# A change to a kernel

A Trainium2 kernel in Tile for eight cores. Each change is traced through the code before it is run; then its result is given, and at the end why.

## The inputs

From the reference program:

~~~python
kernel_name = 'mk_adaln_attn_ffn_d1_seqx_r8_ec3b6a'
~~~

The reference program's inputs, by name, type and shape, before any split over the cores:

~~~text
x: bfloat16 [8, 128, 256]
cond_2048: bfloat16 [8, 256]
L0_cond_coupling: bfloat16 [256, 256]
L0_cond_bias: bfloat16 [256]
L0_attn_qkv: bfloat16 [256, 768]
L0_attn_o_proj: bfloat16 [256, 256]
L0_attn_gamma: bfloat16 [256]
L0_attn_beta: bfloat16 [256]
L0_cond2_Wq: bfloat16 [16, 128, 8]
L0_cond2_Wk: bfloat16 [16, 128, 8]
L0_cond2_Wv: bfloat16 [16, 128, 8]
L0_cond2_Wo: bfloat16 [128, 128]
L0_ffn_w_gate_up: bfloat16 [2048, 256]
L0_ffn_w_down: bfloat16 [256, 1024]
~~~

## The kernel

This version passes the check below.

~~~python
import numpy as np
import ml_dtypes
import concourse.bass as bass
import concourse.tile as tile
from concourse import mybir
F32 = mybir.dt.float32
BF16 = mybir.dt.bfloat16
ALU = mybir.AluOpType
ACT = mybir.ActivationFunctionType
AX = mybir.AxisListType
T = 128
N = 256
H = 0.01
EPS = 0.08
AL = 0.7
BE = 0.8
KP = H * EPS
DQMAX = 0.1
GA = (-0.9753, -0.5039, -0.2423, -0.1527, -0.2281, -0.1057, -0.1073, -0.306)
GS = (-0.3691, -0.9016, -0.9312, -1.0478)
G0 = 0.7904
QMAX = 17.0
CC = H**3 / 3.0
def _tables():
    x = KP * BE
    R = 1 - x + x**2 / 2 - x**3 / 6 + x**4 / 24
    w0 = (1 - R) / x
    ps = AL / BE
    t = np.arange(T)
    Rt = R**t
    S = np.zeros((T, T))
    for tp in range(1, T):
        S[0, tp] = w0 * R ** (tp - 1) / 2
        for j in range(1, tp):
            S[j, tp] = w0 * (R ** (tp - 1 - j) + R ** (tp - j)) / 2
        S[tp, tp] = w0 / 2
    I = np.eye(T)
    L1 = -KP * H * S
    L2 = (1 - x / 2) * L1 - (KP * H / 2) * I
    L4 = (1 - x) * L1 - KP * H * I
    L = np.stack([L1, L2, L4 + L1, -L1], axis=1)
    def hl(v):
        hi = v.astype(ml_dtypes.bfloat16).astype(np.float64)
        return hi, v - hi
    rows = np.zeros((6, 3, T))
    rows[0] = 1.0
    rows[1] = -1.0
    for v, f in enumerate((0.0, 0.5, 1.0)):
        uq = 1 - (1 - f * x) * Rt
        uo = -ps * uq
        rows[2, v], rows[3, v] = hl(uq)
        rows[4, v], rows[5, v] = hl(uo)
    rows = rows[[1, 2, 3, 0, 4, 5]]
    return rows.astype(ml_dtypes.bfloat16), L.astype(ml_dtypes.bfloat16)
def input_shard_spec():
    core = ("core_a", "core_b", "hbm")
    return {"x": (core, None, None), "cond_2048": (core, None)}
def kernel(tc, ins, outs):
    nc = tc.nc
    out = outs[0]
    V, S, G, PE = nc.vector, nc.scalar, nc.gpsimd, nc.tensor
    const_cm = tc.sbuf_pool(name="const", bufs=1)
    const = const_cm.__enter__()
    psum_cm = tc.psum_pool(name="psum", bufs=1)
    psum = psum_cm.__enter__()
    cnt = [0]
    def bank(shape, dt=F32, tag="sv", bufs=None):
        bufs = {"sv": 4, "pr": 3, "dm": 1}[tag]
        cnt[0] += 1
        w = 512 if dt == F32 else 1024
        t = psum.tile([128, w], dt, name=f"{tag}{cnt[0]}", tag=tag, bufs=bufs)
        n = int(np.prod(shape[1:]))
        v = t[0 : shape[0], 0:n]
        if len(shape) == 3:
            v = v.rearrange("p (a b) -> p a b", a=shape[1])
        return v
    def sb(shape, dt, name):
        return const.tile(shape, dt, name=name)
    rows_np, L_np = _tables()
    rows_d = nc.inline_tensor(rows_np, name="rows_tab")
    L_d = nc.inline_tensor(L_np, name="drift_tab")
    order = tc.manual_schedule()
    order.__enter__()
    rows = sb([128, N], BF16, "rows")
    xs = sb([128, N], BF16, "xs")
    q0r = sb([1, N], BF16, "q0r")
    CT = sb([128, 2, N], BF16, "CT")
    rtab = sb([128, 3, T], BF16, "rtab")
    L = sb([128, 4, T], BF16, "L")
    gb = sb([2, N], BF16, "gb")
    WT = sb([128, 6, N], BF16, "WT")
    Wop = sb([128, 2, N], BF16, "Wop")
    w2 = sb([128, 3, 8], BF16, "w2")
    Wo2 = sb([128, 128], BF16, "Wo2")
    hB = sb([128, N], BF16, "hB")
    WguT = sb([128, 2, 2048], BF16, "WguT")
    WdT = sb([128, 8, N], BF16, "WdT")
    cond = ins["cond_2048"]
    ident = sb([128, 128], BF16, "ident")
    S.preload_act_table_set("exp_and_others")
    ones = sb([128, 128], BF16, "ones")
    V.memset(rows[:], 1.0)
    V.memset(ones[:], 1.0)
    nc.scalar.dma_start_transpose(out=CT[:], in_=ins["L0_cond_coupling"][:, :])
    nc.sync.dma_start(out=q0r[:], in_=cond[0:1, :])
    nc.sync.dma_start(out=xs[:], in_=ins["x"][0])
    nc.sync.dma_start(out=rows[0:3, :], in_=cond[0:1, :].broadcast_to([3, N]))
    G.dma_start(out=rows[3:4, :], in_=ins["L0_cond_bias"][:].rearrange("(o n) -> o n", o=1))
    G.memset(rtab[:], 0.0)
    nc.sync.dma_start(out=rtab[0:6], in_=rows_d[:, :, :])
    nc.sync.dma_start(out=L[:], in_=L_d[:, :, :])
    nc.sync.dma_start_transpose(out=WT[:], in_=ins["L0_attn_qkv"][:, :])
    nc.sync.dma_start(out=gb[0:1, :], in_=ins["L0_attn_gamma"][:].rearrange("(o n) -> o n", o=1))
    nc.sync.dma_start(out=gb[1:2, :], in_=ins["L0_attn_beta"][:].rearrange("(o n) -> o n", o=1))
    nc.sync.dma_start(out=Wop[:], in_=ins["L0_attn_o_proj"][:, :].rearrange("(a p) m -> p a m", p=128))
    nc.sync.dma_start(out=w2[:, 0, :], in_=ins["L0_cond2_Wq"][1])
    nc.sync.dma_start(out=w2[:, 1, :], in_=ins["L0_cond2_Wk"][1])
    nc.sync.dma_start(out=w2[:, 2, :], in_=ins["L0_cond2_Wv"][1])
    nc.sync.dma_start(out=Wo2[:], in_=ins["L0_cond2_Wo"][:, :])
    nc.sync.dma_start(out=hB[:], in_=cond[0:1, :].broadcast_to([128, N]))
    nc.sync.dma_start_transpose(out=WguT[:], in_=ins["L0_ffn_w_gate_up"][:, :])
    nc.sync.dma_start_transpose(out=WdT[:], in_=ins["L0_ffn_w_down"][:, :])
    G.memset(ident[:], 0.0)
    G.affine_select(out=ident[:], in_=ident[:], compare_op=ALU.not_equal, fill=1.0,
                    base=0, pattern=[[-1, 128]], channel_multiplier=1)
    identn = sb([128, 128], BF16, "identn")
    cmask = sb([128, 128], BF16, "cmask")
    ident3 = sb([128, 128], BF16, "ident3")
    Pc = sb([128, 2, N], BF16, "Pc")
    onesN = sb([128, 128], BF16, "onesN")
    grate = sb([128, T], F32, "grate")
    for i, v in enumerate(GA):
        V.memset(grate[:, i * 16 : i * 16 + 16], H * v)
    gtab = sb([128, T], BF16, "gtab")
    G.memset(gtab[:], 0.0)
    G.memset(gtab[0:4, :], 1.0)
    for i, v in enumerate(GS):
        G.memset(gtab[0:3, i * 32 : i * 32 + 32], v / 3.0)
    hbias = sb([128, 1], F32, "hbias")
    V.memset(hbias[:], H)
    g0bias = sb([128, 1], F32, "g0bias")
    V.memset(g0bias[:], H * G0)
    epsb = sb([128, 1], F32, "epsb")
    V.memset(epsb[:], 1e-5)
    V.memset(onesN[:], 1.0 / N)
    V.memset(Pc[:], -1.0 / N)
    Pc3 = sb([128, 2, N], BF16, "Pc3")
    V.memset(Pc3[:], -H / (3.0 * N))
    for t in (identn, cmask, ident3):
        V.memset(t[:], 0.0)
    def diagonal(t, v):
        G.affine_select(out=t, in_=t, compare_op=ALU.not_equal, fill=v, base=0, pattern=[[-1, 128]], channel_multiplier=1)
    dm = [bank([128, 512], tag="dm")]
    def warm(n):
        for _ in range(n):
            PE.matmul(dm[0][:, 0:128], ones[:], ones[:], start=True, stop=True)
    warm(16)
    vT = sb([128, 2], F32, "vT")
    pv = bank([128, 2], tag="pr")
    for a in range(2):
        PE.matmul(pv[:, a : a + 1], q0r[:, a * 128 : a * 128 + 128], ones[0:1, 0:1], start=True, stop=True)
    def x_mm(ps, a, start=True, stop=False):
        PE.matmul(ps, xs[:, a * 128 : a * 128 + 128], ident[:], start=start, stop=stop)
    def row_mm(ps, a, v, start=False):
        PE.matmul(ps, rows[:, a * 128 : a * 128 + 128], rtab[:, v - 2, :], start=start, stop=False)
    warm(5)
    Qs = [sb([128, 2, T + 1], F32, f"Qit{i}") for i in range(2)]
    z = sb([128, 2 * T + 2], F32, "z")
    s0 = sb([128, 2], F32, "s0")
    th0 = sb([128, 2], BF16, "th0")
    A0 = sb([128, 2, T], F32, "Ast")
    S.activation(th0[:], pv, ACT.Tanh)
    S.activation(s0[:], pv, ACT.Abs)
    S.mul(Qs[0][:, :, 0:1], pv.rearrange("p (a o) -> p a o", o=1), 1.0 / H)
    for a in range(2):
        S.activation(A0[:, a, :], grate[:], ACT.Exp, scale=s0[:, a : a + 1], bias=g0bias[:])
    V.tensor_copy(vT[:], pv)
    q0 = vT[:].rearrange("p (a o) -> p a o", o=1)
    for Qt in Qs[1:]:
        G.tensor_scalar(out=Qt[:, :, 0:1], in0=q0, scalar1=1.0 / H, scalar2=0.0, op0=ALU.mult, op1=ALU.add)
    diagonal(identn[:], -1.0)
    diagonal(ident3[:], H / 3.0)
    G.affine_select(out=cmask[:], in_=cmask[:], compare_op=ALU.is_ge, fill=-1e30, base=0, pattern=[[-1, 128]], channel_multiplier=1)
    ps0 = [bank([128, T]) for _ in range(2)]
    for a in range(2):
        for k in range(2):
            PE.matmul(ps0[a], CT[:, k, a * 128 : a * 128 + 128], th0[:, k : k + 1].broadcast_to([128, T]), start=(k == 0), stop=False)
        PE.matmul(ps0[a], rows[:, a * 128 : a * 128 + 128], gtab[:], start=False, stop=False)
        x_mm(ps0[a], a, start=False, stop=True)
    for a in range(2):
        V.tensor_tensor_scan(out=Qs[0][:, a, 1:], data0=A0[:, a, :], data1=ps0[a],
                             initial=Qs[0][:, a, 0:1], op0=ALU.mult, op1=ALU.add)
    vg = sb([128, 2, 2], F32, "vg")
    M = sb([128, 2, N], BF16, "M")
    VOw = sb([128, 2, N], BF16, "VOw")
    vgb = sb([128, 2], BF16, "vgb")
    bB = sb([128, 2, 128], BF16, "bB")
    u = sb([128, 2, 128], BF16, "u")
    wqk = sb([8, 2, 128], BF16, "wqk")
    Gqk = sb([128, 128], BF16, "Gqk")
    WvR = sb([128, 16, 8], BF16, "WvR")
    WvT = sb([128, 128], BF16, "WvT")
    Wvs = sb([128, 128], BF16, "Wvs")
    Bm = sb([128, N], F32, "Bm")
    def p_gb():
        pg_ = bank([128, 2, 2], tag="pr")
        for a in range(2):
            PE.matmul(pg_[:, a, :], gb[0:2, a * 128 : a * 128 + 128], ident[0:2, 0:2], start=True, stop=True)
        def fin():
            S.copy(vg[:], pg_)
            S.copy(vgb[:], pg_[:, :, 1])
        return fin
    def p_m():
        pm = bank([128, 2, N], tag="dm")
        for a in range(2):
            for k in range(2):
                PE.matmul(pm[:, a, :], WT[:, k, a * 128 : a * 128 + 128], WT[:, 2 + k, :], start=(k == 0), stop=(k == 1))
        return [lambda a=a: S.mul(M[:, a, :], pm[:, a, :], 1.0 / 16.0) for a in range(2)]
    pvo_ = []
    def p_vo(a):
        if a == 0:
            pvo_.append(bank([128, 2, N], tag="pr"))
        for k in range(2):
            PE.matmul(pvo_[0][:, a, :], WT[:, 4 + k, a * 128 : a * 128 + 128], Wop[:, k, :], start=(k == 0), stop=(k == 1))
        return lambda: S.copy(VOw[:], pvo_[0])
    def p_u():
        pu = bank([128, 2], tag="pr")
        for m in range(2):
            for a in range(2):
                PE.matmul(pu[:, m : m + 1], M[:, a, m * 128 : m * 128 + 128], vgb[:, a : a + 1], start=(a == 0), stop=(a == 1))
        return lambda: V.tensor_copy(u[:], pu.rearrange("p (m o) -> p m o", o=1).broadcast_to([128, 2, 128]))
    def p_wqk():
        pt = bank([8, 2, 128], BF16, tag="pr")
        for i in range(2):
            PE.transpose(pt[:, i, :], w2[:, i, :], ident[:])
        return lambda: S.copy(wqk[:], pt)
    def p_g():
        pt = bank([128, 128], tag="pr")
        PE.matmul(pt, wqk[:, 0, :], wqk[:, 1, :], start=True, stop=True)
        return lambda: S.mul(Gqk[:], pt, 1.0 / (8.0**0.5))
    def p_wv():
        pt = bank([128, 128], BF16, tag="pr")
        PE.transpose(pt, WvR[:].rearrange("p g d -> p (g d)"), ident[:])
        return lambda: S.copy(WvT[:], pt)
    def p_wvs():
        pt = bank([128, 128], tag="pr")
        PE.matmul(pt, WvT[:], Wo2[:], start=True, stop=True)
        return lambda: S.copy(Wvs[:], pt)
    def p_bm():
        G.tensor_scalar(out=Bm[:], in0=hB[:], scalar1=-1.0, scalar2=1e30, op0=ALU.add, op1=ALU.mult)
    qT = {}
    def cast_T(Q, i):
        qb = sb([128, 2, T], BF16, f"qb{i}")
        G.tensor_copy(qb[:], Q[:, :, 0:T])
        return qb
    def pe_T(qb, i):
        pq = bank([128, 2, T], BF16, tag="pr")
        for a in range(2):
            PE.transpose(pq[:, a, :], qb[:, a, :], ident[:])
        qt = sb([128, 2, T], BF16, f"qT{i}")
        qT[i] = qt
        return lambda: S.copy(qt[:], pq)
    def drift_mm(ps, drift):
        for a in range(2):
            for i, l in drift:
                PE.matmul(ps[a], qT[i][:, a, :], L[:, l, :], start=False, stop=False)
    def pre(v):
        ps = [bank([128, T]) for _ in range(2)]
        for a in range(2):
            x_mm(ps[a], a)
            row_mm(ps[a], a, v)
        return ps
    def close_mm(ps, th, w, idm, between=lambda: None):
        for a in range(2):
            for k in range(2):
                PE.matmul(ps[a], CT[:, k, a * 128 : a * 128 + 128], th[:, k, :], start=False, stop=False)
            PE.matmul(ps[a], idm[:], w[:, a, :], start=False, stop=True)
            if a == 0:
                between()
    ps = pre(2)
    warm(8)
    pending = []
    Q, Qn = Qs
    Qa = [Q[:, a, 0:T] for a in range(2)]
    sp = sb([128, 2, T], F32, "spc")
    th = sb([128, 2, T], BF16, "thc")
    w = sb([128, 2, T], BF16, "wc")
    A = sb([128, 2, T], F32, "A")
    E = sb([128, 2, T], F32, "E")
    qb = sb([128, 2, T], BF16, "qb2")
    qT[2] = sb([128, 2, T], BF16, "qT2")
    pq = [bank([128, T], BF16, tag="pr") for _ in range(2)]
    S.activation(sp[:, 0, :], Qa[0], ACT.Square, scale=CC**0.5)
    S.activation(th[:, 0, :], Qa[0], ACT.Tanh, scale=H)
    S.activation(sp[:, 1, :], Qa[1], ACT.Square, scale=CC**0.5)
    S.activation(th[:, 1, :], Qa[1], ACT.Tanh, scale=H)
    G.tensor_copy(qb[:, 0, :], Qa[0])
    V.tensor_copy(qb[:, 1, :], Qa[1])
    for a in range(2):
        G.tensor_scalar(out=E[:, a, :], in0=sp[:, a, :], scalar1=-1.5, scalar2=1.0 + H / 2, op0=ALU.mult, op1=ALU.add)
    for a in range(2):
        diagonal(Pc[:, a, a * 128 : a * 128 + 128], 1.0 - 1.0 / N)
        diagonal(Pc3[:, a, a * 128 : a * 128 + 128], H / 3.0 * (1.0 - 1.0 / N))
    PE.transpose(pq[0], qb[:, 0, :], ident[:])
    PE.matmul(ps[0], CT[:, 0, 0:128], th[:, 0, :], start=False, stop=False)
    PE.transpose(pq[1], qb[:, 1, :], ident[:])
    PE.matmul(ps[1], CT[:, 0, 128:256], th[:, 0, :], start=False, stop=False)
    V.scalar_tensor_tensor(out=w[:, 0, :], in0=sp[:, 0, :], scalar=2.0, in1=Qa[0], op0=ALU.mult, op1=ALU.mult)
    V.tensor_copy(qT[2][:, 0, :], pq[0])
    V.scalar_tensor_tensor(out=w[:, 1, :], in0=sp[:, 1, :], scalar=2.0, in1=Qa[1], op0=ALU.mult, op1=ALU.mult)
    PE.matmul(ps[0], ident[:], w[:, 0, :], start=False, stop=False)
    S.copy(qT[2][:, 1, :], pq[1])
    for a in range(2):
        S.activation(A[:, a, :], sp[:, a, :], ACT.Exp, scale=-3.0, bias=hbias[:])
    PE.matmul(ps[0], qT[2][:, 0, :], L[:, 0, :], start=False, stop=False)
    for a in range(2):
        PE.matmul(ps[a], CT[:, 1, a * 128 : a * 128 + 128], th[:, 1, :], start=False, stop=(a == 0))
    PE.matmul(ps[1], qT[2][:, 1, :], L[:, 0, :], start=False, stop=False)
    PE.matmul(ps[1], ident[:], w[:, 1, :], start=False, stop=True)
    nps = pre(2)
    b = sb([128, 2, T], F32, "b")
    for a in range(2):
        V.tensor_mul(b[:, a, :], ps[a], E[:, a, :])
    for a in range(2):
        V.tensor_tensor_scan(out=Qn[:, a, 1:], data0=A[:, a, :], data1=b[:, a, :], initial=Qn[:, a, 0:1],
                             op0=ALU.mult, op1=ALU.add)
    ps = nps
    warm(8)
    pending = []
    Q = Qs[1]
    Qc = [Q[:, a, 0:T] for a in range(2)]
    Q1 = [Q[:, a, 1:] for a in range(2)]
    XA = sb([128, 2, T], F32, "XA")
    XB = sb([128, 2, T], F32, "XB")
    XC = sb([128, 2, T], F32, "XC")
    XD = sb([128, 2, T], F32, "XD")
    hQ = sb([128, 2, T], BF16, "hQ")
    Ar = sb([128, 2, T], F32, "Ar")
    qb = cast_T(Q, 3)
    Q3x = sb([128, 2, T], F32, "Q3x")
    G.tensor_scalar(out=Q3x[:], in0=Q[:, :, 1:], scalar1=3.0, scalar2=0.0, op0=ALU.mult, op1=ALU.add)
    G.tensor_tensor(out=XA[:], in0=Q3x[:], in1=Q[:, :, 0:T], op=ALU.add)
    Qa = Qc
    for k in range(4):
        sp = sb([128, 2, T], F32, f"sr{k}")
        th = sb([128, 2, T], BF16, f"tr{k}")
        w = sb([128, 2, T], BF16, f"wr{k}")
        S.activation(sp[:, 0, :], Qa[0], ACT.Square, scale=CC**0.5)
        if k == 0:
            for a in range(2):
                S.activation(th[:, a, :], Qa[a], ACT.Tanh, scale=H)
        else:
            S.activation(th[:], Qx[:], ACT.Tanh, scale=H)
        V.scalar_tensor_tensor(out=sp[:, 1, :], in0=Qa[1], scalar=CC, in1=Qa[1], op0=ALU.mult, op1=ALU.mult)
        for a in range(2):
            V.scalar_tensor_tensor(out=w[:, a, :], in0=sp[:, a, :], scalar=-H, in1=Qa[a], op0=ALU.add, op1=ALU.mult)
        if k == 0:
            drift_mm(ps, [(2, 0)])
        if k == 0:
            close_mm(ps, th, w, identn, lambda: pending.insert(0, pe_T(qb, 3)))
            sr0 = sp
            nps = pre(3)
            for e in pending:
                e()
            drift_mm(nps, [(3, 1)])
            pm0, pm1 = p_m()
            pm0()
            pending = [pm1, p_gb()]
        else:
            close_mm(ps, th, w, identn)
        if k == 1:
            nps = pre(3)
            for e in pending:
                e()
            drift_mm(nps, [(3, 1)])
            S.activation(Ar[:, 0, :], sr0[:, 0, :], ACT.Exp, scale=-3.0, bias=hbias[:])
            p_vo(0)
            pending = [p_vo(1)]
        elif k == 2:
            nps = pre(4)
            for e in pending:
                e()
            drift_mm(nps, [(3, 2), (2, 3)])
            pu_evac = p_u()
            pending = []
            dm[0] = bank([128, 512], tag="dm")
        if k < 3:
            Qx = sb([128, 2, T], F32, f"Q{k + 2}")
            for a in range(2):
                V.scalar_tensor_tensor(out=Qx[:, a, :], in0=ps[a], scalar=0.5 if k < 2 else 1.0, in1=Qc[a], op0=ALU.mult, op1=ALU.add)
            if k == 0:
                Q2 = Qx
                G.tensor_tensor(out=XB[:], in0=Q2[:], in1=XA[:], op=ALU.subtract)
            elif k == 1:
                Q3 = Qx
                Q3y = sb([128, 2, T], F32, "Q3y")
                G.tensor_scalar(out=Q3y[:], in0=Q3[:], scalar1=2.0, scalar2=0.0, op0=ALU.mult, op1=ALU.add)
                G.tensor_tensor(out=XC[:], in0=Q3y[:], in1=XB[:], op=ALU.add)
            else:
                Q4 = Qx
            Qa = [Qx[:, a, :] for a in range(2)]
            ps = nps
    S.activation(Ar[:, 1, :], sr0[:, 1, :], ACT.Exp, scale=-3.0, bias=hbias[:])
    S.preload_act_table_set("natural_log_exp_and_others")
    for a in range(2):
        G.tensor_tensor(out=XD[:, a, :], in0=Q4[:, a, :], in1=XC[:, a, :], op=ALU.add)
    dl = sb([128, 2, T], BF16, "dl")
    r = sb([128, 2, T], F32, "r")
    for a in range(2):
        V.scalar_tensor_tensor(out=r[:, a, :], in0=ps[a], scalar=0.5, in1=XD[:, a, :], op0=ALU.mult, op1=ALU.add)
    for a in range(2):
        V.tensor_tensor_scan(out=dl[:, a, :], data0=Ar[:, a, :], data1=r[:, a, :], initial=0.0, op0=ALU.mult, op1=ALU.add)
    pu_evac()
    G.tensor_scalar(out=hQ[:], in0=Q[:, :, 1:], scalar1=H, scalar2=0.0, op0=ALU.mult, op1=ALU.add)
    G.tensor_copy(bB[:], vg[:, :, 1:2].broadcast_to([128, 2, 128]))
    G.tensor_copy(WvR[:], w2[:, 2:3, :].broadcast_to([128, 16, 8]))
    p_bm()
    cnt_ = sb([128, 1], F32, "cnt")
    okb = sb([128, 1], BF16, "okb")
    bad = sb([1, 1], mybir.dt.int32, "bad")
    zz = sb([128, 2, 2 * T], F32, "zz")
    zj = sb([128, 2 * T + 2], BF16, "zj")
    zc = sb([128, 2 * T], F32, "zc")
    G.tensor_scalar(out=zc[:], in0=hQ[:].rearrange("p a t -> p (a t)"), scalar1=1.0 / QMAX, scalar2=0.0, op0=ALU.mult, op1=ALU.add)
    G.tensor_tensor(out=zz[:, 1, :], in0=zc[:], in1=zc[:], op=ALU.mult)
    def zsq():
        S.activation(zz[:, 0, :], dl[:].rearrange("p a t -> p (a t)"), ACT.Square, scale=H / (3.0 * DQMAX))
        S.activation(z[:, 2 * T :].rearrange("p (a o) -> p a o", o=1), q0, ACT.Square, scale=1.0 / QMAX)
    def check_1():
        V.tensor_scalar(out=zj[:], in0=z[:], scalar1=1.0, scalar2=0.0, op0=ALU.is_le, op1=ALU.add, accum_out=cnt_[:])
    def check_2():
        V.tensor_scalar(out=okb[:], in0=cnt_[:], scalar1=float(2 * T + 2), scalar2=None, op0=ALU.not_equal)
    def check_3():
        pbad = bank([1, 1], tag="pr")
        PE.matmul(pbad, okb[:], ones[:, 0:1], start=True, stop=True)
        S.copy(bad[:], pbad)
    y = sb([128, N], BF16, "y")
    def post(terms, sfx):
        first = sfx == ""
        def sb_(shape, dt, name):
            return sb(shape, dt, name + sfx)
        x1 = sb_([128, N], F32, "x1")
        x1b = sb_([128, N], BF16, "x1b")
        Rm = sb_([128, N], F32, "Rm")
        c2 = sb_([128, 2, T], BF16, "c2")
        cg = sb_([128, 2, T], BF16, "cg")
        pcc = [bank([128, T]) for _ in range(2)]
        n = 2 * len(terms)
        for i, (cb, P, _) in enumerate(terms):
            if i and first:
                warm(8)
            for a in range(2):
                for m in range(2):
                    PE.matmul(pcc[m], P[:, a, m * 128 : m * 128 + 128], cb[:, a, :], start=(i + a == 0), stop=(2 * i + a == n - 1))
        S.activation(c2[:, 1, :], pcc[1], ACT.Square)
        V.tensor_scalar(out=cg[:, 0, :], in0=pcc[0], scalar1=vg[:, 0, 0:1], scalar2=None, op0=ALU.mult)
        S.activation(cg[:, 1, :], pcc[1], ACT.Copy, scale=vg[:, 1, 0:1])
        S.activation(c2[:, 0, :], pcc[0], ACT.Square)
        if first:
            zsq()
            warm(4)
        prs = bank([128, N], tag="pr")
        Y = sb_([128, 2, T], BF16, "Y")
        py = [bank([128, T]) for _ in range(2)]
        for a in range(2):
            for m in range(2):
                PE.matmul(py[m], M[:, a, m * 128 : m * 128 + 128], cg[:, a, :], start=(a == 0), stop=(a == 1))
        V.tensor_copy(Y[:, 0, :], py[0])
        pvr = bank([128, T + 1], tag="pr")
        for a in range(2):
            PE.matmul(pvr[:, 0:T], onesN[:], c2[:, a, :], start=(a == 0), stop=(a == 1))
        for a in range(2):
            PE.matmul(pvr[:, T : T + 1], c2[:, a, :], onesN[:, 0:1], start=(a == 0), stop=(a == 1))
        V.tensor_copy(Y[:, 1, :], py[1])
        pur = bank([128, T], tag="sv")
        for a in range(2):
            PE.matmul(pur, u[:, a, :], cg[:, a, :], start=(a == 0), stop=(a == 1))
        psc = bank([128, T])
        PE.matmul(psc, ident[:], cmask[:], start=True, stop=False)
        for a in range(2):
            PE.matmul(psc, Y[:, a, :], cg[:, a, :], start=False, stop=(a == 1))
        pvo = bank([128, N], tag="pr")
        for a in range(2):
            PE.matmul(pvo, cg[:, a, :], VOw[:, a, :], start=(a == 0), stop=(a == 1))
        PE.matmul(prs, ident[:], xs[:], start=True, stop=False)
        for a in range(2):
            PE.matmul(prs, bB[:, a, :], VOw[:, a, :], start=False, stop=False)
        for i, (cb, _, I) in enumerate(terms):
            for a in range(2):
                PE.matmul(prs[:, a * 128 : a * 128 + 128], cb[:, a, :], I[:], start=False, stop=(2 * i + a == n - 1))
        lnv = sb_([128, T + 1], F32, "lnv")
        rbc = sb_([128, T + 1], F32, "rbc")
        S.activation(lnv[:], pvr, ACT.Ln, bias=epsb[:])
        S.activation(rbc[:], lnv[:], ACT.Exp, scale=-0.5)
        rb, rc = rbc[:, 0:T], rbc[:, T : T + 1]
        R = sb_([128, N], F32, "R")
        VO = sb_([128, N], BF16, "VO")
        S.activation(VO[:], pvo, ACT.Copy, scale=rc)
        S1 = sb_([128, T], F32, "S1")
        Us = sb_([128, T], F32, "Us")
        Ub = sb_([128, T], F32, "Ub")
        V.tensor_copy(Us[:], pur)
        G.tensor_tensor(out=Ub[:], in0=Us[:], in1=rb, op=ALU.mult)
        if first:
            G.tensor_tensor(out=z[:, 0 : 2 * T], in0=zz[:, 0, :], in1=zz[:, 1, :], op=ALU.add)
        V.scalar_tensor_tensor(out=S1[:], in0=psc, scalar=rc, in1=rb, op0=ALU.mult, op1=ALU.mult)
        Sn = sb_([128, T], F32, "Sn")
        nm = sb_([128, 1], F32, "nm")
        V.tensor_tensor_reduce(out=Sn[:], in0=S1[:], in1=Ub[:], scale=-1.0, scalar=3e38, op0=ALU.add, op1=ALU.min, accum_out=nm[:])
        den = sb_([128, 1], F32, "den")
        ex = sb_([128, T], BF16, "ex")
        S.activation(ex[:], Sn[:], ACT.Exp, scale=-1.0, bias=nm[:])
        V.tensor_copy(R[:], prs)
        V.tensor_reduce(out=den[:], in_=ex[:], op=ALU.add, axis=AX.X)
        if first:
            e1, e2 = p_wqk(), p_wv()
        rden = sb_([128, 1], F32, "rden")
        pe_ = bank([128, T], BF16, tag="pr")
        if first:
            warm(5)
        PE.transpose(pe_, ex[:], ident[:])
        exT = sb_([128, T], BF16, "exT")
        V.tensor_copy(exT[:], pe_)
        V.reciprocal(rden[:], den[:])
        if first:
            check_1()
            e1()
            e2()
            e1, e2 = p_g(), p_wvs()
            e1()
            e2()
        po = bank([128, N])
        PE.matmul(po, exT[:], VO[:], start=True, stop=True)
        half = [slice(j * 128, j * 128 + 128) for j in range(2)]
        for c in half:
            V.scalar_tensor_tensor(out=x1b[:, c], in0=po[:, c], scalar=rden[:], in1=R[:, c], op0=ALU.mult, op1=ALU.add)
        if first:
            warm(4)
        hT = sb_([128, 2, 128], BF16, "hT")
        Z = sb_([128, 2, 128], BF16, "Z")
        xh = sb_([128, N], BF16, "xh")
        pz = [bank([128, 128]) for _ in range(2)]
        for j in range(2):
            PE.matmul(pz[j], Gqk[:], x1b[:, j * 128 : j * 128 + 128], start=True, stop=True)
        for c in half:
            V.tensor_mul(xh[:, c], x1b[:, c], hB[:, c])
        if first:
            check_2()
        S.copy(Z[:, 0, :], pz[0])
        V.tensor_copy(Z[:, 1, :], pz[1])
        xl = sb_([128, N], BF16, "xl")
        VW = sb_([128, 2, 128], BF16, "VW")
        pvw = bank([128, 2, 128], tag="pr")
        for k in range(2):
            PE.matmul(pvw[:, k, :], x1b[:, k * 128 : k * 128 + 128], Wvs[:], start=True, stop=True)
        S.copy(VW[:], pvw)
        S.activation(x1[:], po, ACT.Copy, scale=rden[:])
        G.tensor_tensor(out=Rm[:], in0=R[:], in1=x1b[:], op=ALU.subtract)
        G.tensor_tensor(out=xl[:], in0=x1[:], in1=Rm[:], op=ALU.add)
        sc, ats = [], []
        for j in range(2):
            pS = bank([128, N])
            PE.matmul(pS, Z[:, j, :], xh[:], start=True, stop=True)
            Sm = sb_([128, N], F32, f"Sm{j}")
            mj = sb_([128, 1], F32, f"mj{j}")
            V.tensor_tensor_reduce(out=Sm[:], in0=pS, in1=Bm[:], scale=-1.0, scalar=3e38, op0=ALU.add, op1=ALU.min, accum_out=mj[:])
            dj = sb_([128, 1], F32, f"dj{j}")
            at = sb_([128, N], BF16, f"at{j}")
            if j == 0:
                S.activation(at[:], Sm[:], ACT.Exp, scale=-1.0, bias=mj[:])
            else:
                S.activation(at[:], Sm[:], ACT.Exp, scale=-1.0, bias=mj[:], accum_out=dj[:])
            ats.append((at, dj))
        if first:
            check_3()
            S.preload_act_table_set("silu_and_others")
            warm(8)
        pd = [bank([128, 128], tag="sv") for _ in range(2)]
        for c in range(2):
            PE.matmul(pd[c], ident[:], x1b[:, c * 128 : c * 128 + 128], start=True, stop=False)
        hh = sb_([128, 8, 128], BF16, "hh")
        ss = [sb_([128, 1], F32, f"sc{j}") for j in range(2)]
        atT = [sb_([128, 2, 128], BF16, f"atT{j}") for j in range(2)]
        V.tensor_reduce(out=ats[0][1][:], in_=ats[0][0][:], op=ALU.add, axis=AX.X)
        phs = []
        for j in range(2):
            pat = bank([128, 2, 128], BF16, tag="pr")
            for k in range(2):
                PE.transpose(pat[:, k, :], ats[j][0][:, k * 128 : k * 128 + 128], ident[:])
            V.tensor_copy(atT[j][:], pat)
            if j == 0:
                for i in range(2):
                    V.reciprocal(ss[i][:], ats[i][1][:])
                for c in range(2):
                    PE.matmul(pd[c], ident[:], xl[:, c * 128 : c * 128 + 128], start=False, stop=False)
        for j in range(2):
            ph = bank([128, 128], tag="sv")
            for k in range(2):
                PE.matmul(ph, atT[j][:, k, :], VW[:, k, :], start=(k == 0), stop=(k == 1))
            V.tensor_scalar(out=hT[:, j, :], in0=ph, scalar1=ss[j][:], scalar2=vT[:, j : j + 1], op0=ALU.mult, op1=ALU.mult)
        pgu = {}
        def gu(g, j):
            if j == 0:
                pgu[g] = bank([128, 2, 128], tag=("sv", "pr", "pr", "pr", "dm", "sv", "sv", "pr")[len(pgu)])
            for i in range(2):
                o = (g * 2 + i) * 128
                PE.matmul(pgu[g][:, i, :], WguT[:, j, o : o + 128], hT[:, j, :], start=(j == 0 and i == 0), stop=(j == 1 and i == 1))
        for g in (0, 1, 4):
            gu(g, 0)
        for g in (0, 1, 4):
            gu(g, 1)
        for g in (2, 5, 3, 6, 7):
            gu(g, 0)
            gu(g, 1)
        sg = sb_([128, 8, 128], BF16, "sg")
        for g in range(4):
            S.activation(sg[:, 2 * g : 2 * g + 2, :], pgu[g], ACT.Silu)
        for g in range(4):
            for i in ((slice(2 * g, 2 * g + 2),) if g < 3 else (slice(6, 7), slice(7, 8))):
                V.tensor_mul(hh[:, i, :], sg[:, i, :], pgu[g + 4][:, i.start - 2 * g : i.stop - 2 * g, :])
        for i in range(8):
            for c in range(2):
                PE.matmul(pd[c], hh[:, i, :], WdT[:, i, c * 128 : c * 128 + 128], start=False, stop=(i == 7))
        S.copy(y[:, 0:128], pd[0])
        V.tensor_copy(y[:, 128:256], pd[1])
    def sequential():
        cs = sb([128, 2, T], BF16, "cs")
        DT = sb([128, 2, T], F32, "DTs")
        pbias = bank([128, 2])
        for a in range(2):
            PE.matmul(pbias[:, a : a + 1], rows[:, a * 128 : a * 128 + 128], ident[:, 3:4], start=True, stop=True)
        bs = sb([128, 2], F32, "bs")
        V.tensor_copy(bs[:], pbias)
        for a in range(2):
            ps = bank([128, T])
            PE.matmul(ps, xs[:, a * 128 : a * 128 + 128], ident[:], start=True, stop=True)
            V.tensor_scalar(out=DT[:, a, :], in0=ps, scalar1=bs[:, a : a + 1], scalar2=None, op0=ALU.add)
        q = sb([128, 2], F32, "q_s")
        p = sb([128, 2], F32, "p_s")
        V.tensor_copy(q[:], q0.rearrange("p a o -> p (a o)"))
        V.tensor_copy(p[:], q0.rearrange("p a o -> p (a o)"))
        v2 = lambda n, dt=F32: sb([128, 2], dt, n)
        th, t1, dq, dp, base, accq, accp, qn, pn = (
            [v2(f"th_s{i}", BF16) for i in range(4)], [v2(f"t1_s{i}") for i in range(4)],
            [v2(f"dq_s{i}") for i in range(4)], [v2(f"dp_s{i}") for i in range(4)],
            v2("base_s"), v2("accq_s"), v2("accp_s"), [v2(f"qn_s{i}") for i in range(3)], [v2(f"pn_s{i}") for i in range(3)])
        with tc.For_i(0, T) as i:
            V.tensor_copy(base[:], DT[:, :, bass.ds(i, 1)].rearrange("p a o -> p (a o)"))
            qs, pst = q, p
            for st in range(4):
                S.activation(th[st][:], qs[:], ACT.Tanh)
                pk = bank([128, 2])
                for a in range(2):
                    for k in range(2):
                        PE.matmul(pk[:, a : a + 1], CT[:, k, a * 128 : a * 128 + 128], th[st][:, k : k + 1],
                                  start=(k == 0), stop=(k == 1))
                t = t1[st]
                V.tensor_mul(t[:], qs[:], qs[:])
                V.tensor_scalar(out=t[:], in0=t[:], scalar1=-1.0 / 3.0, scalar2=1.0, op0=ALU.mult, op1=ALU.add)
                V.tensor_mul(t[:], t[:], qs[:])
                V.tensor_sub(t[:], t[:], pst[:])
                V.tensor_add(t[:], t[:], base[:])
                V.tensor_add(dq[st][:], t[:], pk)
                V.scalar_tensor_tensor(out=dp[st][:], in0=pst[:], scalar=-BE, in1=qs[:], op0=ALU.mult, op1=ALU.add)
                V.tensor_scalar(out=dp[st][:], in0=dp[st][:], scalar1=AL, scalar2=EPS, op0=ALU.add, op1=ALU.mult)
                w = 1.0 if st in (0, 3) else 2.0
                if st == 0:
                    V.tensor_copy(accq[:], dq[st][:])
                    V.tensor_copy(accp[:], dp[st][:])
                else:
                    V.scalar_tensor_tensor(out=accq[:], in0=dq[st][:], scalar=w, in1=accq[:], op0=ALU.mult, op1=ALU.add)
                    V.scalar_tensor_tensor(out=accp[:], in0=dp[st][:], scalar=w, in1=accp[:], op0=ALU.mult, op1=ALU.add)
                if st < 3:
                    c = H * 0.5 if st < 2 else H
                    V.scalar_tensor_tensor(out=qn[st][:], in0=dq[st][:], scalar=c, in1=q[:], op0=ALU.mult, op1=ALU.add)
                    V.scalar_tensor_tensor(out=pn[st][:], in0=dp[st][:], scalar=c, in1=p[:], op0=ALU.mult, op1=ALU.add)
                    qs, pst = qn[st], pn[st]
            for s_, a_ in ((q, accq), (p, accp)):
                V.scalar_tensor_tensor(out=s_[:], in0=a_[:], scalar=H / 6.0, in1=s_[:], op0=ALU.mult, op1=ALU.add)
                V.tensor_scalar(out=s_[:], in0=s_[:], scalar1=-20.0, scalar2=20.0, op0=ALU.max, op1=ALU.min)
            V.tensor_copy(cs[:, :, bass.ds(i, 1)].rearrange("p a o -> p (a o)"), q[:])
        return cs
    post([(hQ, Pc, ident), (dl, Pc3, ident3)], "")
    every = sb([128, 8, N], BF16, "every")
    gather = tc.collective(replica_groups=[list(range(8))], shared_outs=[every[:]], sems=4)
    cc = gather.__enter__()
    flag = nc.values_load(bad[:], min_val=0, max_val=128)
    with tc.If(flag != 0, preferred_fallthrough_block=False):
        post([(sequential(), Pc, ident)], "s")
    nc.sync.dma_start(out=out[0], in_=y[:])
    qs = [slice(h * 32, h * 32 + 32) for h in range(4)]
    inc = [cc.remote_dma_broadcast_einops(every[qs[h]], y[qs[h]], remote_sem=cc.sems[h], repeat="R p f -> S p R f") for h in range(4)]
    for h in range(4):
        cc.wait_inc(cc.sems[h], inc[h], acquire=[every[qs[h]]])
        (nc.scalar, nc.sync)[h % 2].dma_start(out=out[1:8, qs[h], :].rearrange("r p f -> p r f"), in_=every[qs[h], 1:8])
    gather.__exit__(None, None, None)
    order.__exit__(None, None, None)
    psum_cm.__exit__(None, None, None)
    const_cm.__exit__(None, None, None)
~~~

## The check

Each version is built for the chip and then run in the instruction-level simulator with its race detector on. The run must end, and the outputs must be finite and agree with the reference within bounds. A version can fail by a data race, a semaphore race, a deadlock, NaN or inf, wrong values, a read of memory that it has not written, or a refusal by the build. The simulator fills memory that was never written with NaN and refuses most reads of bytes that still belong to an earlier tile. Tile gives a tile its slot at its first write; tiles of one tag take their slots in the order in which the code first writes them, while other ready work may be reordered; a deadlock over slots is found when the kernel is built.

## Change 1, to the kernel above

~~~diff
--- before.py
+++ after.py
@@ -140,13 +140,17 @@
     V.memset(hbias[:], H)
     g0bias = sb([128, 1], F32, "g0bias")
     V.memset(g0bias[:], H * G0)
-    epsb = sb([128, 1], F32, "epsb")
-    V.memset(epsb[:], 1e-5)
+    epsb = sb([128, 2], F32, "epsb")
+    V.memset(epsb[:, 0:1], 1e-5 / (H * H))
+    V.memset(epsb[:, 1:2], 1e-5)
     V.memset(onesN[:], 1.0 / N)
     V.memset(Pc[:], -1.0 / N)
     Pc3 = sb([128, 2, N], BF16, "Pc3")
-    V.memset(Pc3[:], -H / (3.0 * N))
-    for t in (identn, cmask, ident3):
+    V.memset(Pc3[:], -1.0 / (3.0 * N))
+    ident2 = sb([128, 128], BF16, "ident2")
+    identh = [sb([128, 128], BF16, f"identh{i}") for i in range(2)]
+    hh_ = float(ml_dtypes.bfloat16(H))
+    for t in (identn, cmask, ident2, ident3, *identh):
         V.memset(t[:], 0.0)
     def diagonal(t, v):
         G.affine_select(out=t, in_=t, compare_op=ALU.not_equal, fill=v, base=0, pattern=[[-1, 128]], channel_multiplier=1)
@@ -164,7 +168,7 @@
     def row_mm(ps, a, v, start=False):
         PE.matmul(ps, rows[:, a * 128 : a * 128 + 128], rtab[:, v - 2, :], start=start, stop=False)
     warm(5)
-    Qs = [sb([128, 2, T + 1], F32, f"Qit{i}") for i in range(2)]
+    Qs = [sb([128, 2, T + 1], dt, f"Qit{i}") for i, dt in enumerate((F32, BF16))]
     z = sb([128, 2 * T + 2], F32, "z")
     s0 = sb([128, 2], F32, "s0")
     th0 = sb([128, 2], BF16, "th0")
@@ -179,7 +183,7 @@
     for Qt in Qs[1:]:
         G.tensor_scalar(out=Qt[:, :, 0:1], in0=q0, scalar1=1.0 / H, scalar2=0.0, op0=ALU.mult, op1=ALU.add)
     diagonal(identn[:], -1.0)
-    diagonal(ident3[:], H / 3.0)
+    diagonal(ident2[:], 2.0)
     G.affine_select(out=cmask[:], in_=cmask[:], compare_op=ALU.is_ge, fill=-1e30, base=0, pattern=[[-1, 128]], channel_multiplier=1)
     ps0 = [bank([128, T]) for _ in range(2)]
     for a in range(2):
@@ -249,14 +253,10 @@
     def p_bm():
         G.tensor_scalar(out=Bm[:], in0=hB[:], scalar1=-1.0, scalar2=1e30, op0=ALU.add, op1=ALU.mult)
     qT = {}
-    def cast_T(Q, i):
-        qb = sb([128, 2, T], BF16, f"qb{i}")
-        G.tensor_copy(qb[:], Q[:, :, 0:T])
-        return qb
     def pe_T(qb, i):
         pq = bank([128, 2, T], BF16, tag="pr")
         for a in range(2):
-            PE.transpose(pq[:, a, :], qb[:, a, :], ident[:])
+            PE.transpose(pq[:, a, :], qb[:, a, 0:T], ident[:])
         qt = sb([128, 2, T], BF16, f"qT{i}")
         qT[i] = qt
         return lambda: S.copy(qt[:], pq)
@@ -270,13 +270,6 @@
             x_mm(ps[a], a)
             row_mm(ps[a], a, v)
         return ps
-    def close_mm(ps, th, w, idm, between=lambda: None):
-        for a in range(2):
-            for k in range(2):
-                PE.matmul(ps[a], CT[:, k, a * 128 : a * 128 + 128], th[:, k, :], start=False, stop=False)
-            PE.matmul(ps[a], idm[:], w[:, a, :], start=False, stop=True)
-            if a == 0:
-                between()
     ps = pre(2)
     warm(8)
     pending = []
@@ -300,7 +293,12 @@
         G.tensor_scalar(out=E[:, a, :], in0=sp[:, a, :], scalar1=-1.5, scalar2=1.0 + H / 2, op0=ALU.mult, op1=ALU.add)
     for a in range(2):
         diagonal(Pc[:, a, a * 128 : a * 128 + 128], 1.0 - 1.0 / N)
-        diagonal(Pc3[:, a, a * 128 : a * 128 + 128], H / 3.0 * (1.0 - 1.0 / N))
+        diagonal(Pc3[:, a, a * 128 : a * 128 + 128], (1.0 - 1.0 / N) / 3.0)
+    dl0 = sb([128, 2, 1], F32, "dl0")
+    dl1 = sb([128, 2, 1], F32, "dl1")
+    G.tensor_scalar(out=dl1[:], in0=Qn[:, :, 0:1], scalar1=-3.0, scalar2=0.0, op0=ALU.mult, op1=ALU.add)
+    G.tensor_scalar(out=dl0[:], in0=Q[:, :, 0:1], scalar1=3.0, scalar2=0.0, op0=ALU.mult, op1=ALU.add)
+    G.tensor_tensor(out=dl0[:], in0=dl0[:], in1=dl1[:], op=ALU.add)
     PE.transpose(pq[0], qb[:, 0, :], ident[:])
     PE.matmul(ps[0], CT[:, 0, 0:128], th[:, 0, :], start=False, stop=False)
     PE.transpose(pq[1], qb[:, 1, :], ident[:])
@@ -322,96 +320,96 @@
     for a in range(2):
         V.tensor_mul(b[:, a, :], ps[a], E[:, a, :])
     for a in range(2):
-        V.tensor_tensor_scan(out=Qn[:, a, 1:], data0=A[:, a, :], data1=b[:, a, :], initial=Qn[:, a, 0:1],
+        V.tensor_tensor_scan(out=Qn[:, a, 1:], data0=A[:, a, :], data1=b[:, a, :], initial=Q[:, a, 0:1],
                              op0=ALU.mult, op1=ALU.add)
     ps = nps
-    warm(8)
-    pending = []
+    nps = pre(3)
+    drift_mm(ps, [(2, 0)])
+    warm(4)
+    pm0, pm1 = p_m()
     Q = Qs[1]
     Qc = [Q[:, a, 0:T] for a in range(2)]
-    Q1 = [Q[:, a, 1:] for a in range(2)]
     XA = sb([128, 2, T], F32, "XA")
     XB = sb([128, 2, T], F32, "XB")
     XC = sb([128, 2, T], F32, "XC")
     XD = sb([128, 2, T], F32, "XD")
-    hQ = sb([128, 2, T], BF16, "hQ")
     Ar = sb([128, 2, T], F32, "Ar")
-    qb = cast_T(Q, 3)
     Q3x = sb([128, 2, T], F32, "Q3x")
     G.tensor_scalar(out=Q3x[:], in0=Q[:, :, 1:], scalar1=3.0, scalar2=0.0, op0=ALU.mult, op1=ALU.add)
-    G.tensor_tensor(out=XA[:], in0=Q3x[:], in1=Q[:, :, 0:T], op=ALU.add)
-    Qa = Qc
-    for k in range(4):
-        sp = sb([128, 2, T], F32, f"sr{k}")
-        th = sb([128, 2, T], BF16, f"tr{k}")
-        w = sb([128, 2, T], BF16, f"wr{k}")
-        S.activation(sp[:, 0, :], Qa[0], ACT.Square, scale=CC**0.5)
-        if k == 0:
-            for a in range(2):
-                S.activation(th[:, a, :], Qa[a], ACT.Tanh, scale=H)
-        else:
-            S.activation(th[:], Qx[:], ACT.Tanh, scale=H)
-        V.scalar_tensor_tensor(out=sp[:, 1, :], in0=Qa[1], scalar=CC, in1=Qa[1], op0=ALU.mult, op1=ALU.mult)
-        for a in range(2):
-            V.scalar_tensor_tensor(out=w[:, a, :], in0=sp[:, a, :], scalar=-H, in1=Qa[a], op0=ALU.add, op1=ALU.mult)
-        if k == 0:
-            drift_mm(ps, [(2, 0)])
-        if k == 0:
-            close_mm(ps, th, w, identn, lambda: pending.insert(0, pe_T(qb, 3)))
-            sr0 = sp
+    G.tensor_tensor(out=XA[:], in0=Q3x[:], in1=Qn[:, :, 0:T], op=ALU.add)
+    diagonal(identh[0][:], hh_)
+    diagonal(identh[1][:], H - hh_)
+    diagonal(ident3[:], H / 3.0)
+    def stage_tiles(k):
+        return (sb([128, 2, T], F32, f"sr{k}"), sb([128, 2, T], BF16, f"tr{k}"), sb([128, 2, T], BF16, f"wr{k}"))
+    def add_Q(ps, idm):
+        for a in range(2):
+            PE.matmul(ps[a], idm[:], Qc[a], start=False, stop=False)
+    def close_mm(ps, th, w):
+        def c_mm(a, k):
+            PE.matmul(ps[a], CT[:, k, a * 128 : a * 128 + 128], th[:, k, :], start=False, stop=(a == 0 and k == 1))
+        c_mm(0, 0)
+        c_mm(1, 0)
+        PE.matmul(ps[0], identn[:], w[:, 0, :], start=False, stop=False)
+        c_mm(0, 1)
+        c_mm(1, 1)
+        PE.matmul(ps[1], identn[:], w[:, 1, :], start=False, stop=True)
+    sr0, th, w = stage_tiles(0)
+    pT = pe_T(Q, 3)
+    add_Q(ps, ident2)
+    add_Q(nps, ident2)
+    S.activation(sr0[:, 0, :], Qc[0], ACT.Square, scale=CC**0.5)
+    for a in range(2):
+        S.activation(th[:, a, :], Qc[a], ACT.Tanh, scale=H)
+    V.scalar_tensor_tensor(out=w[:, 0, :], in0=sr0[:, 0, :], scalar=-H, in1=Qc[0], op0=ALU.add, op1=ALU.mult)
+    V.scalar_tensor_tensor(out=sr0[:, 1, :], in0=Qc[1], scalar=CC, in1=Qc[1], op0=ALU.mult, op1=ALU.mult)
+    V.scalar_tensor_tensor(out=w[:, 1, :], in0=sr0[:, 1, :], scalar=-H, in1=Qc[1], op0=ALU.add, op1=ALU.mult)
+    close_mm(ps, th, w)
+    pT()
+    pm0()
+    gb_evac = p_gb()
+    p_vo(0)
+    vo_evac = p_vo(1)
+    drift_mm(nps, [(3, 1)])
+    for k in range(1, 4):
+        P, ps = ps, nps
+        f = 0.5 if k < 3 else 1.0
+        sp, th, w = stage_tiles(k)
+        for a in range(2):
+            S.activation(sp[:, a, :], P[a], ACT.Square, scale=(CC * f**3) ** 0.5)
+            S.activation(th[:, a, :], P[a], ACT.Tanh, scale=H * f)
+        for a in range(2):
+            V.scalar_tensor_tensor(out=w[:, a, :], in0=sp[:, a, :], scalar=-H * f, in1=P[a], op0=ALU.add, op1=ALU.mult)
+        close_mm(ps, th, w)
+        for a in range(2):
+            if k == 1:
+                V.scalar_tensor_tensor(out=XB[:, a, :], in0=P[a], scalar=0.5, in1=XA[:, a, :], op0=ALU.mult, op1=ALU.subtract)
+            elif k == 2:
+                V.tensor_add(XC[:, a, :], P[a], XB[:, a, :])
+            else:
+                V.tensor_add(XD[:, a, :], P[a], XC[:, a, :])
+        if k == 1:
+            pm1()
+            gb_evac()
             nps = pre(3)
-            for e in pending:
-                e()
+            add_Q(nps, ident)
             drift_mm(nps, [(3, 1)])
-            pm0, pm1 = p_m()
-            pm0()
-            pending = [pm1, p_gb()]
-        else:
-            close_mm(ps, th, w, identn)
-        if k == 1:
-            nps = pre(3)
-            for e in pending:
-                e()
-            drift_mm(nps, [(3, 1)])
-            S.activation(Ar[:, 0, :], sr0[:, 0, :], ACT.Exp, scale=-3.0, bias=hbias[:])
-            p_vo(0)
-            pending = [p_vo(1)]
         elif k == 2:
+            vo_evac()
             nps = pre(4)
-            for e in pending:
-                e()
             drift_mm(nps, [(3, 2), (2, 3)])
             pu_evac = p_u()
-            pending = []
             dm[0] = bank([128, 512], tag="dm")
-        if k < 3:
-            Qx = sb([128, 2, T], F32, f"Q{k + 2}")
-            for a in range(2):
-                V.scalar_tensor_tensor(out=Qx[:, a, :], in0=ps[a], scalar=0.5 if k < 2 else 1.0, in1=Qc[a], op0=ALU.mult, op1=ALU.add)
-            if k == 0:
-                Q2 = Qx
-                G.tensor_tensor(out=XB[:], in0=Q2[:], in1=XA[:], op=ALU.subtract)
-            elif k == 1:
-                Q3 = Qx
-                Q3y = sb([128, 2, T], F32, "Q3y")
-                G.tensor_scalar(out=Q3y[:], in0=Q3[:], scalar1=2.0, scalar2=0.0, op0=ALU.mult, op1=ALU.add)
-                G.tensor_tensor(out=XC[:], in0=Q3y[:], in1=XB[:], op=ALU.add)
-            else:
-                Q4 = Qx
-            Qa = [Qx[:, a, :] for a in range(2)]
-            ps = nps
-    S.activation(Ar[:, 1, :], sr0[:, 1, :], ACT.Exp, scale=-3.0, bias=hbias[:])
+    for a in range(2):
+        S.activation(Ar[:, a, :], sr0[:, a, :], ACT.Exp, scale=-3.0, bias=hbias[:])
     S.preload_act_table_set("natural_log_exp_and_others")
-    for a in range(2):
-        G.tensor_tensor(out=XD[:, a, :], in0=Q4[:, a, :], in1=XC[:, a, :], op=ALU.add)
     dl = sb([128, 2, T], BF16, "dl")
     r = sb([128, 2, T], F32, "r")
     for a in range(2):
         V.scalar_tensor_tensor(out=r[:, a, :], in0=ps[a], scalar=0.5, in1=XD[:, a, :], op0=ALU.mult, op1=ALU.add)
     for a in range(2):
-        V.tensor_tensor_scan(out=dl[:, a, :], data0=Ar[:, a, :], data1=r[:, a, :], initial=0.0, op0=ALU.mult, op1=ALU.add)
+        V.tensor_tensor_scan(out=dl[:, a, :], data0=Ar[:, a, :], data1=r[:, a, :], initial=dl0[:, a, :], op0=ALU.mult, op1=ALU.add)
     pu_evac()
-    G.tensor_scalar(out=hQ[:], in0=Q[:, :, 1:], scalar1=H, scalar2=0.0, op0=ALU.mult, op1=ALU.add)
     G.tensor_copy(bB[:], vg[:, :, 1:2].broadcast_to([128, 2, 128]))
     G.tensor_copy(WvR[:], w2[:, 2:3, :].broadcast_to([128, 16, 8]))
     p_bm()
@@ -420,9 +418,9 @@
     bad = sb([1, 1], mybir.dt.int32, "bad")
     zz = sb([128, 2, 2 * T], F32, "zz")
     zj = sb([128, 2 * T + 2], BF16, "zj")
-    zc = sb([128, 2 * T], F32, "zc")
-    G.tensor_scalar(out=zc[:], in0=hQ[:].rearrange("p a t -> p (a t)"), scalar1=1.0 / QMAX, scalar2=0.0, op0=ALU.mult, op1=ALU.add)
-    G.tensor_tensor(out=zz[:, 1, :], in0=zc[:], in1=zc[:], op=ALU.mult)
+    zc = sb([128, 2, T], F32, "zc")
+    G.tensor_scalar(out=zc[:], in0=Q[:, :, 1:], scalar1=H / QMAX, scalar2=0.0, op0=ALU.mult, op1=ALU.add)
+    G.tensor_tensor(out=zz[:, 1, :], in0=zc[:].rearrange("p a t -> p (a t)"), in1=zc[:].rearrange("p a t -> p (a t)"), op=ALU.mult)
     def zsq():
         S.activation(zz[:, 0, :], dl[:].rearrange("p a t -> p (a t)"), ACT.Square, scale=H / (3.0 * DQMAX))
         S.activation(z[:, 2 * T :].rearrange("p (a o) -> p a o", o=1), q0, ACT.Square, scale=1.0 / QMAX)
@@ -487,10 +485,12 @@
             PE.matmul(prs, bB[:, a, :], VOw[:, a, :], start=False, stop=False)
         for i, (cb, _, I) in enumerate(terms):
             for a in range(2):
-                PE.matmul(prs[:, a * 128 : a * 128 + 128], cb[:, a, :], I[:], start=False, stop=(2 * i + a == n - 1))
+                for j, idm in enumerate(I):
+                    PE.matmul(prs[:, a * 128 : a * 128 + 128], cb[:, a, :], idm[:], start=False,
+                              stop=(2 * i + a == n - 1 and j == len(I) - 1))
         lnv = sb_([128, T + 1], F32, "lnv")
         rbc = sb_([128, T + 1], F32, "rbc")
-        S.activation(lnv[:], pvr, ACT.Ln, bias=epsb[:])
+        S.activation(lnv[:], pvr, ACT.Ln, bias=epsb[:, 0:1] if first else epsb[:, 1:2])
         S.activation(rbc[:], lnv[:], ACT.Exp, scale=-0.5)
         rb, rc = rbc[:, 0:T], rbc[:, T : T + 1]
         R = sb_([128, N], F32, "R")
@@ -680,13 +680,13 @@
                 V.tensor_scalar(out=s_[:], in0=s_[:], scalar1=-20.0, scalar2=20.0, op0=ALU.max, op1=ALU.min)
             V.tensor_copy(cs[:, :, bass.ds(i, 1)].rearrange("p a o -> p (a o)"), q[:])
         return cs
-    post([(hQ, Pc, ident), (dl, Pc3, ident3)], "")
+    post([(Q[:, :, 1:], Pc, identh), (dl, Pc3, [ident3])], "")
     every = sb([128, 8, N], BF16, "every")
     gather = tc.collective(replica_groups=[list(range(8))], shared_outs=[every[:]], sems=4)
     cc = gather.__enter__()
     flag = nc.values_load(bad[:], min_val=0, max_val=128)
     with tc.If(flag != 0, preferred_fallthrough_block=False):
-        post([(sequential(), Pc, ident)], "s")
+        post([(sequential(), Pc, [ident])], "s")
     nc.sync.dma_start(out=out[0], in_=y[:])
     qs = [slice(h * 32, h * 32 + 32) for h in range(4)]
     inc = [cc.remote_dma_broadcast_einops(every[qs[h]], y[qs[h]], remote_sem=cc.sems[h], repeat="R p f -> S p R f") for h in range(4)]
~~~

### Trace

1. Hunks in order.
- `epsb` becomes [128,2], with `1e-5 / (H * H)` and `1e-5`. `Pc3` loses its factor H. `ident2` and `identh[0..1]` are added and zeroed.
- `Qs[1]` becomes BF16.
- `diagonal(ident2[:], 2.0)` takes the early place of `ident3`.
- `cast_T` goes, and `pe_T` slices `0:T` itself. The old `close_mm` goes.
- `dl0` and `dl1` (F32, [128,2,1]) are added on GpSimd.
- The last scan of the first part starts from the F32 `Q[:, a, 0:1]`.
- The stage loop is rewritten. Iterates stay in PSUM (`sv` tag), `p_m` moves up (`dm`), and `p_gb` and `p_vo` (`pr`) follow stage 0.
- The `dl` scan starts from `dl0`. `hQ` goes, and `zc` reads `Q`.
- `post` takes lists of identities and selects an `epsb` column.

2. Does each new constant have a writer before its first reader? `ident2`, `ident3` and `identh` are zeroed by `for t in (identn, cmask, ident2, ident3, *identh)`. `ident2` gets its diagonal long before `add_Q(ps, ident2)`. `identh` and `ident3` get theirs after `XA`, and are read only in `post`. `hh_` is defined before `diagonal(identh[0][:], hh_)`. Both columns of `epsb` are memset. All are written first.

3. Does the BF16 `Qn` have every column written? Column 0 comes from the GpSimd loop over `Qs[1:]`, and columns 1 to 128 from the scan. A row holds 129 elements, so the a=1 plane starts at byte 258 and `Q[:, 1, 1:]` at byte 260, while `Q[:, 0, 1:]` starts at byte 2. The Trainium skill's SBUF page on operand start alignment asks only for a multiple of the element size, 2 here. Matmul moving and stationary operands, the transpose input and the VectorE operands all meet it. The transpose goes from BF16 into a BF16 bank at columns 0 and 128, with unit step and even runs. A scan with BF16 output already exists for `dl`, with the same argument forms.

4. `dl0`: `dl1 = -3*Qn[0]` and `dl0 = 3*Q[0]`, then their sum. Which `Q` is this? At that line `Q, Qn = Qs` holds, so Q is the F32 tile, with column 0 from `S.mul(Qs[0]...)`. The result is 3(Q0 - bf16(Q0)), the initial value of three times the error that `dl` represents. Its [128,1] F32 slice serves as `initial`.

5. Stage algebra. Write K for a stage's increment in units of Q.
- Stage 0 leaves ps = 2Q + K1, because of `add_Q(ps, ident2)`. So Q2 = 0.5·P at k=1.
- The next accumulator also gets 2Q, so Q3 = 0.5·P at k=2.
- The one made at k=1 gets `add_Q(nps, ident)`, so Q4 = P at k=3, where f=1.0.
- The one made at k=2 gets none, so the final ps = K4.

Do the scales match? `sp` = CC·f³·P² and `w` = (sp - H·f)·P = (CC·Qx² - H)·Qx with Qx = f·P. `Tanh` has scale H·f. This is the old expression.

The sums are XB = 0.5P - XA = Q2 - XA, XC = P + XB = 2Q3 + XB and XD = Q4 + XC. With `r` = 0.5·K4 + XD the defect equals 3·RK4(Q) - 3Q[t+1], as before. Row and drift indices stay pre(2)/(2,0), pre(3)/(3,1), pre(3)/(3,1) and pre(4)/(3,2),(2,3).

6. Does rounding Q to BF16 ruin accuracy? For |Q| between 256 and 512 the rounding error is at most 1, or 0.01 in q. It enters the defect, since `XA`, stage 0 and the transposes all read the same rounded Q, and `dl` carries it back with factor exp(H - H·q²). What remains is coupling on the small error, of order H times 0.01, plus the rounding of `dl`: about 3·2^-9·H/3, near 2e-5. The guard's term is (dl·H/3/0.1)², about 0.01 for that error, so rounding alone does not raise the flag.

7. Scaling in `post`. The centred input is now Q + dl/3, which is 1/H times the old one. The variance grows by 1/H², epsilon by the same, and `rc` and `rb` shrink by H. Every use of `cg` is multiplied by `rc` or `rb`: `VO` by rc, `S1` by rc·rb, `Ub` by rb. The `bB` term does not use `cg`. The mask -1e30 times rc·rb stays hugely negative and finite. The residual uses hh_ + (H - hh_) = H for Q and H/3 for `dl`. The branch copy takes `[ident]` and `epsb[:, 1:2]`, in old units. The suspicion of a missed factor finds no place.

8. Accumulation flags. `close_mm` ends bank 0 at `c_mm(0, 1)` (a == 0 and k == 1), after `identn` on w[0], and bank 1 at w[1]. Each bank started with `x_mm`, one accumulator per 512-wide bank, so no second `first_mm` clears bits (the skill's PSUM rule on zero regions). In `prs`, stop falls at i=1, a=1, j=0 in the first call, where n=4, and at i=0, a=1, j=0 in the other, where n=2.

9. `sv` slots (4). ps0 holds A,B; pre(2) C,D; the second pre(2) takes A,B after the first scans. The moved pre(3) needs C,D, whose last readers are the two `V.tensor_mul(b...)`, already written. At k=1 a new pair needs stage 0's pair, last read by `XB` above it. At k=2 the pair read by `XC` is reused. `post` takes the pair read by `XD`, then the one read by `r`. For these pairs, no first write precedes its slot's last reader in code.

10. `pr` slots (3). pv, pq[0] and pq[1] are all read before `pe_T`. `pe_T`, `p_gb` and `p_vo` then take the three. `p_u` comes at k=2 after `pT()`, `gb_evac()` and `vo_evac()`. `pu_evac` precedes `post`. Is qT[3] copied before use? `pT()` stands before `drift_mm(nps, [(3, 1)])`.

11. `dm` (1 slot). `warm(4)` uses the old tile before `p_m()`. No warm runs again until `dm[0] = bank(...)` at k=2, after `pm1()` at k=1. A warm on a displaced tile would be a stale access, and there is none. M's halves are both written before `p_u`, and `vgb` by `gb_evac`.

12. Engine legality and conflicts. The new VectorE instructions take at most one PSUM input (P with `sp`, `XA`, `XB` or `XC`). GpSimd reads only SBUF tiles. ScalarE and VectorE both read the P banks, and Tile orders accesses to the same bank. PE writes other banks at that time. Cross-engine dependencies run forward in code order, so no cycle forms. `Ar` uses Exp before the table preload and `sr0` is still its own tile. `zc`'s rearrange covers a whole contiguous tile.

13. No fault was found. The riskiest new access is the set of stage reads straight from `P[a]` while the slots rotate. It is closed by the `XB`/`XC`/`XD` reads placed before each `nps = pre(...)` or the end of the loop. Precision is the residual risk, closed by `initial=dl0[:, a, :]` with the defect `r`. The forecast is a pass.

Verdict before the run: it passes the check (chance of passing: 86 in 100).

### Result

The version passed the check.

## Why change 1 passed

A near version deadlocked:

~~~text
concourse.bass_interp.DeadlockException: Deadlock detected!
Tile dm13_340 (needed by I-341, InstMatmult from kernel.py::221) is waiting for a slot of tag 'dm' of pool 'psum' (bufs=1); all of that tag's slots are held by dm1_185.
If the tiles on a line above must be live at the same time, raise bufs= for their tag or give some of them another tag.
Core 0, ins I-342, InstMatmult from kernel.py::221 deadlocked waiting for instruction I-341, InstMatmult from kernel.py::221 to start in instruction I-342
Core 0, ins I-343, InstMatmult from kernel.py::221 deadlocked waiting for instruction I-342, InstMatmult from kernel.py::221 to start in instruction I-343
[cut]
~~~

From that version to this one:

~~~diff
--- before.py
+++ after.py
@@ -326,4 +326,5 @@
     nps = pre(3)
     drift_mm(ps, [(2, 0)])
+    warm(4)
     pm0, pm1 = p_m()
     Q = Qs[1]
@@ -355,5 +356,4 @@
         PE.matmul(ps[1], identn[:], w[:, 1, :], start=False, stop=True)
     sr0, th, w = stage_tiles(0)
-    warm(4)
     pT = pe_T(Q, 3)
     add_Q(ps, ident2)
~~~

The place most easily broken is the single `dm` slot (`bufs = {"sv": 4, "pr": 3, "dm": 1}[tag]`). `warm` keeps writing the tile held in `dm[0]`, while `p_m` asks for a new `dm` tile at its first matmul. The old tile leaves the slot only after all its accessors, and `tc.manual_schedule()` keeps TensorE in the written order, so here every `warm` on it must be written before `p_m()`. Here `warm(4)` stands directly above `pm0, pm1 = p_m()`, and no `warm` follows until `dm[0] = bank([128, 512], tag="dm")` at k == 2, after `pm0()` and `pm1()` have read `p_m`'s tile.

The near version had `warm(4)` after `sr0, th, w = stage_tiles(0)`, below `p_m()`. Its message says `dm13_340`, needed by I-341, waits for the slot held by `dm1_185`. I-341 is `p_m`'s first matmul: `bank` numbers its tiles in order of call, and the thirteenth call, `dm13`, is the one in `p_m`. The displaced `warm` comes later on the same TensorE stream, where the message shows each matmul waiting for the one before it to start, so the old tile's last user waited behind the instruction needing its slot.

The rule comes from the message, the code's `bufs` and its `tc.manual_schedule()`. The kernel before the change was protected by its `warm(8)` ahead of `p_m()`. The near version gave no program, so nothing reached a chip.

The trace in hindsight. Step 11 decided it: it placed `warm(4)` before `p_m()` and found no `warm` until the reassignment of `dm[0]`. One clause there is false: "A warm on a displaced tile would be a stale access". The message shows a slot deadlock instead, because the old tile still holds the slot.

Step 12's "run forward in code order, so no cycle forms" is false as an inference: a slot makes an earlier instruction wait for a later one, as in the near version. Steps 9 to 11 give the slot check that it lacks.

Step 3's "with the same argument forms" is false too: the earlier `dl` scan took `initial=0.0`, a number, while the scan into the BF16 `Qn` takes the slice `Q[:, a, 0:1]`. The run shows that the new combination is accepted.

The pass settles the accuracy doubt of step 6 for the check's inputs. The slot counts, byte offsets and stop indices recount correctly.

To carry over. When an allocation from a tag with one slot is moved earlier, check that every use of the tile it displaces, helper calls such as `warm` included, is written before the new tile's first write.
